# A change to a kernel

A Trainium2 kernel in Tile for eight cores. Each change is traced through the code before it is run; then its result is given, and at the end why.

## The inputs

From the reference program:

~~~python
kernel_name = 'mk_prb_d1_jaxref_r4_21e582'
~~~

The reference program's inputs, by name, type and shape, before any split over the cores:

~~~text
L0_attn_x: bfloat16 [4, 1024, 256]
L0_attn_Wq: bfloat16 [256, 256]
L0_attn_bq: bfloat16 [256]
L0_attn_Wk: bfloat16 [256, 256]
L0_attn_bk: bfloat16 [256]
L0_attn_Wv: bfloat16 [256, 256]
L0_attn_bv: bfloat16 [256]
L0_attn_Wo: bfloat16 [256, 256]
L0_attn_bo: bfloat16 [256]
L0_ffn_Wr: bfloat16 [256, 8]
L0_ffn_W1: bfloat16 [8, 256, 1024]
L0_ffn_b1: bfloat16 [8, 1024]
L0_ffn_W2: bfloat16 [8, 1024, 256]
L0_ffn_b2: bfloat16 [8, 256]
~~~

## The kernel

This version passes the check below.

~~~python
from collections import deque
import numpy as np
import ml_dtypes
from contextlib import ExitStack
from concourse import mybir
import concourse.bass as bass
F32 = mybir.dt.float32
BF = mybir.dt.bfloat16
I32 = mybir.dt.int32
U32 = mybir.dt.uint32
ACT = mybir.ActivationFunctionType
ALU = mybir.AluOpType
AX = mybir.AxisListType
ET = mybir.EngineType
GROUPS = [list(range(8))]
ALL8 = ("core_a", "core_b", "hbm")
N_A = 40
BOUND = (70.0 * 16.0) ** 2
def input_shard_spec():
    return {
        "L0_ffn_W1": (ALL8, None, None),
        "L0_ffn_b1": (ALL8, None),
        "L0_ffn_W2": (ALL8, None, None),
        "L0_ffn_b2": (ALL8, None),
    }
def _constants():
    b = ml_dtypes.bfloat16
    p = np.arange(128)
    ident = np.eye(128)
    upper = (p[:, None] < p[None, :]).astype(np.float32)
    iota = np.broadcast_to(p[None, :], (128, 128))
    perm = np.zeros((2, 128, 128))
    for a in range(2):
        for j in range(4):
            for i in range(16):
                perm[a, (2 * j + a) * 16 + i, 32 * j + i] = 1.0
    m = np.arange(32)
    blk = (p[:, None] // 16 == m[None, :] // 4).astype(np.float32)
    col = np.broadcast_to(np.arange(32)[None, :], (128, 32))
    row = np.broadcast_to(p[:, None], (128, 32))
    cb = np.concatenate([ident, upper, iota, perm[0], perm[1], blk, col, row], axis=1)
    cf = np.zeros((128, 96), np.float32)
    par = (p % 32) // 16
    quad = p // 32
    for a in range(2):
        cf[:, a] = par == a
        cf[:, 2 + a] = (par != a) & (p % 16 < 2)
        for s in range(2):
            cf[:, 4 + 2 * a + s] = (par == a) & (quad % 2 == s)
        for s in range(4):
            cf[:, 8 + 4 * a + s] = (par == a) & (quad == s)
    for k in range(5):
        cf[:, 16 + 7 * k:23 + 7 * k] = np.arange(1, 8)[None, :] * 2.0 ** (12 - 3 * k)
    inv = 1.0 / 10000.0 ** (np.arange(0, 16, 2, dtype=np.float32) / np.float32(16))
    fr = np.arange(1024, dtype=np.float32)[:, None] * inv[None, :]
    fr = np.repeat(fr, 2, axis=1).T
    cos = np.cos(fr)
    sin = np.sin(fr)
    sin[0::2] *= -1.0
    rope = np.stack([cos, sin], axis=1)
    rope = np.concatenate([rope, rope[:, :, :512]], axis=2)
    rope = np.tile(rope, (8, 1, 1))
    return cb.astype(b), cf, rope.astype(b)
def kernel(tc, ins, outs):
    nc = tc.nc
    V, S, P, T, D = nc.vector, nc.scalar, nc.gpsimd, nc.tensor, nc.sync
    x_all = ins["L0_attn_x"][:, :, :].flatten_outer_dims()
    cb_np, cf_np, rope_np = _constants()
    cb_d = nc.inline_tensor(cb_np, name="k_cb")
    cf_d = nc.inline_tensor(cf_np, name="k_cf")
    rope_d = nc.inline_tensor(rope_np, name="k_rope")
    pid = D.partition_id()
    half = pid % 2
    NOSYNC = mybir.DependencyInfo(mybir.DependencyClass.NoSync, mybir.DependencyReason.DATA)
    with ExitStack() as es:
        sb = es.enter_context(tc.sbuf_pool(name="sb", bufs=1))
        wk = es.enter_context(tc.sbuf_pool(name="wk", bufs=3))
        nmp = es.enter_context(tc.sbuf_pool(name="nm", bufs=1))
        pp = es.enter_context(tc.sbuf_pool(name="pp", bufs=8))
        dr = es.enter_context(tc.tile_pool(name="dr", bufs=1, space=bass.MemoryType.DRAM))
        psS = es.enter_context(tc.psum_pool(name="psS", bufs=2))
        psA = es.enter_context(tc.psum_pool(name="psA", bufs=1))
        psM = es.enter_context(tc.psum_pool(name="psM", bufs=2))
        psC = es.enter_context(tc.psum_pool(name="psC", bufs=1))
        x8 = sb.tile([128, 8, 256], BF, name="x8")
        cb = sb.tile([128, 768], BF, name="cb")
        ident, upper, iota = cb[:, 0:128], cb[:, 128:256], cb[:, 256:384]
        perm = [cb[:, 384:512], cb[:, 512:640]]
        blk = cb[:, 640:672]
        wr = sb.tile([128, 2, 8], BF, name="wr")
        W = {nm: sb.tile([128, 2, 256], BF, name="w_" + nm) for nm in ("Wq", "Wk", "Wv")}
        WS = {nm: sb.tile([128, 2, 256], BF, name="ws_" + nm) for nm in ("Wq", "Wk")}
        brow = sb.tile([3, 256], BF, name="brow")
        brs = sb.tile([3, 256], BF, name="brs")
        rope = sb.tile([128, 2, 1024], BF, name="rope")
        cf = sb.tile([128, 96], F32, name="cf")
        bos = sb.tile([1, 2, 256], BF, name="bos")
        wo = sb.tile([128, 2, 256], BF, name="wo")
        w1 = sb.tile([128, 2, 1024], BF, name="w1")
        w2 = sb.tile([128, 8, 256], BF, name="w2")
        b1h = sb.tile([128, 8], BF, name="b1h")
        mhalf = sb.tile([128, 4], F32, name="mhalf")
        ones = sb.tile([128, 128], BF, name="ones")
        mv = sb.tile([128, 8, 2], F32, name="mv")
        rstd = sb.tile([128, 8], F32, name="rstd")
        nmr = sb.tile([128, 8], F32, name="nmr")
        xn = sb.tile([128, 8, 256], BF, name="xn")
        xnT = sb.tile([128, 2, 1024], BF, name="xnT")
        xT = sb.tile([128, 2, 512], BF, name="xT")
        warm = sb.tile([128, 2], F32, name="warm")
        bc = sb.tile([128, 2, 6], F32, name="bc")
        bvs = sb.tile([128, 2], BF, name="bvs")
        a2a_i = sb.tile([128, 8, 12], F32, name="a2a_i")
        a2a_o = sb.tile([128, 8, 12], F32, name="a2a_o")
        pay = sb.tile([128, 32, 7], BF, name="pay")
        one64 = sb.tile([128, 64], F32, name="one64")
        vv = sb.tile([128, 8, 16, 32], BF, name="vv")
        dense = dr.tile([4096, 256], BF, name="dense")
        z = sb.tile([128, 2048], BF, name="z")
        mxc = sb.tile([128, 2], F32, name="mxc")
        def wload(eng, tile, nm):
            eng.dma_start(out=tile[:], in_=ins[nm][:, :].rearrange("(c p) n -> p c n", p=128))
        def swap_pairs(copy, dst, src):
            a = src.rearrange("p (n two) -> p n two", two=2)
            o = dst.rearrange("p (n two) -> p n two", two=2)
            for i in range(2):
                copy(o[:, :, i], a[:, :, 1 - i])
        def flat(t):
            return t[:].rearrange("p c n -> p (c n)")
        def bn(t):
            st = wk.tile([128, 6], F32, name="st")
            V.bn_stats(st[:], x8[:, t, :])
            return st
        def aggr(t, st):
            V.bn_aggr(mv[:, t, :], st[:])
        def inv_std(hh):
            ve = wk.tile([128, 4], F32, name="ve")
            sl = slice(4 * hh, 4 * hh + 4)
            V.tensor_scalar(ve[:], mv[:, sl, 1], 1e-5, None, op0=ALU.add)
            P.tensor_tensor(rstd[:, sl], ve[:], mhalf[:], op=ALU.pow)
        def stats(hh):
            ts = range(4 * hh, 4 * hh + 4)
            prev = None
            for t in ts:
                st = bn(t)
                if prev is not None:
                    aggr(t - 1, prev)
                prev = st
            aggr(4 * hh + 3, prev)
            inv_std(hh)
        def neg_mean(hh, eng):
            sl = slice(4 * hh, 4 * hh + 4)
            if eng is V:
                V.scalar_tensor_tensor(nmr[:, sl], in0=mv[:, sl, 0], scalar=-1.0, in1=rstd[:, sl], op0=ALU.mult, op1=ALU.mult)
            else:
                P.tensor_tensor(nmr[:, sl], mv[:, sl, 0], rstd[:, sl], op=ALU.mult)
                P.tensor_scalar(nmr[:, sl], nmr[:, sl], -1.0, None, op0=ALU.mult)
        def xnorm(t, eng):
            eng.tensor_scalar(xn[:, t, :], x8[:, t, :], rstd[:, t:t + 1], nmr[:, t:t + 1], op0=ALU.mult, op1=ALU.add)
        def transposes(pool, tag, src, t0, copies):
            pt = pool.tile([128, 2, 512], BF, name=tag)
            for t in range(4):
                for c in range(2):
                    T.transpose(pt[:, c, 128 * t:128 * t + 128], src[:, t0 + t, 128 * c:128 * c + 128], ident)
            for c, copy in enumerate(copies):
                copy(c, pt)
        order = es.enter_context(ExitStack())
        order.enter_context(tc.manual_schedule(engines={ET.DVE, ET.Pool, ET.Activation, ET.SP}))
        if True:
            S.dma_start(out=cb[:, 0:736], in_=cb_d[:, :])
            D.dma_start(out=x8[:, 0:4, :], in_=x_all[bass.ds(pid * 512, 512), :].rearrange("(t p) d -> p t d", p=128))
            S.dma_start(out=wr[:], in_=ins["L0_ffn_Wr"][:, :].rearrange("(c p) e -> p c e", p=128))
            wload(S, W["Wq"], "L0_attn_Wq")
            wload(S, W["Wk"], "L0_attn_Wk")
            for i, nm in enumerate(("bq", "bk", "bv")):
                D.dma_start(out=brow[i:i + 1, :], in_=ins["L0_attn_" + nm][:].rearrange("(o n) -> o n", o=1))
            V.memset(warm[:], 0.0)
            P.memset(mhalf[:], -0.5)
            P.memset(ones[:], 1.0)
            P.memset(mxc[:], 0.0)
            P.memset(one64[:], 1.0)
            P.memset(z[:], 0.0)
            P.memset(vv[:, :, :, 16:32], 1.0)
            S.activation(warm[:, 0:1], warm[:, 1:2], ACT.Exp)
            D.dma_start(out=rope[:], in_=rope_d[:, :, bass.ds(half * 512, 1024)])
            D.dma_start(out=cf[:], in_=cf_d[:, :])
            D.dma_start(out=x8[:, 4:8, :], in_=x_all[bass.ds((pid // 2) * 1024 + (1 - half) * 512, 512), :].rearrange("(t p) d -> p t d", p=128))
            wload(D, W["Wv"], "L0_attn_Wv")
            D.dma_start(out=b1h[:], in_=ins["L0_ffn_b1"][0, :].rearrange("(p c) -> p c", p=128))
            D.dma_start(out=bos[:, 0, :], in_=ins["L0_attn_bo"][:].rearrange("(o n) -> o n", o=1))
            D.dma_start(out=bos[:, 1, :], in_=ins["L0_ffn_b2"][:, :])
            wload(D, wo, "L0_attn_Wo")
            D.dma_start(out=w1[:], in_=ins["L0_ffn_W1"][0, :, :].rearrange("(c p) n -> p c n", p=128))
            D.dma_start(out=w2[:], in_=ins["L0_ffn_W2"][0, :, :].rearrange("(p c) n -> p c n", p=128))
            swap_pairs(P.tensor_copy, brs[:], brow[:])
            transposes(psS, "s", x8, 0, [lambda c, pt: S.copy(xT[:], pt[:])])
            stats(0)
            swap_pairs(S.copy, flat(WS["Wq"]), flat(W["Wq"]))
            lg = psC.tile([128, 5, 8], F32, name="c")
            for t in range(4):
                for c in range(2):
                    T.matmul(lg[:, t, :], lhsT=xT[:, c, 128 * t:128 * t + 128], rhs=wr[:, c, :], start=(c == 0), stop=(c == 1))
            for c in range(2):
                T.matmul(lg[:, 4, :], lhsT=ones[:], rhs=wr[:, c, :], start=(c == 0), stop=(c == 1))
            bps = psM.tile([128, 2, 6], F32, name="m")
            for t in range(2):
                T.matmul(bps[:, t, 0:3], lhsT=brow[:, 128 * t:128 * t + 128], rhs=ident[0:3, 0:3], start=True, stop=True)
                T.matmul(bps[:, t, 3:6], lhsT=brs[:, 128 * t:128 * t + 128], rhs=ident[0:3, 0:3], start=True, stop=True)
            b48 = [128, 4, 8]
            b84 = [128, 8, 4]
            csum = wk.tile([128, 1, 8], F32, name="csum")
            lo = sb.tile([128, 4, 8], F32, name="lo")
            mx = wk.tile([128, 4], F32, name="mx")
            sm = wk.tile([128, 4], F32, name="sm")
            rc = wk.tile([128, 4], F32, name="rc")
            ex = sb.tile([128, 4, 8], F32, name="ex")
            V.tensor_copy(csum[:], lg[:, 4:5, :])
            V.tensor_tensor(lo[:], csum[:].to_broadcast(b48), mv[:, 0:4, 0:1].to_broadcast(b48), op=ALU.mult)
            V.tensor_tensor(lo[:], lg[:, 0:4, :], lo[:], op=ALU.subtract)
            neg_mean(0, V)
            V.tensor_tensor(lo[:], lo[:], rstd[:, 0:4].unsqueeze(2).to_broadcast(b48), op=ALU.mult)
            P.tensor_copy(a2a_i[:, :, 4:8], rstd[:, 0:4].unsqueeze(1).to_broadcast(b84))
            P.tensor_copy(a2a_i[:, :, 8:12], nmr[:, 0:4].unsqueeze(1).to_broadcast(b84))
            xnorm(0, V)
            V.tensor_reduce(mx[:], lo[:], axis=AX.X, op=ALU.max)
            xnorm(1, V)
            V.tensor_tensor(lo[:], lo[:], mx[:].unsqueeze(2).to_broadcast(b48), op=ALU.subtract)
            S.activation(ex[:], lo[:], ACT.Exp)
            xnorm(2, V)
            xnorm(3, V)
            V.tensor_reduce(sm[:], ex[:], axis=AX.X, op=ALU.add)
            S.copy(bc[:], bps[:])
            swap_pairs(S.copy, flat(WS["Wk"]), flat(W["Wk"]))
            V.reciprocal(rc[:], sm[:])
            V.tensor_tensor(a2a_i[:, :, 0:4].rearrange("p e t -> p t e"), ex[:], rc[:].unsqueeze(2).to_broadcast(b48), op=ALU.mult)
            transposes(psS, "s", xn, 0, [lambda c, pt: S.copy(xnT[:, 0, 0:512], pt[:, 0, :]), lambda c, pt: V.tensor_copy(xnT[:, 1, 0:512], pt[:, 1, :])])
            with tc.collective(replica_groups=GROUPS, shared_outs=[a2a_o[:]], sems=1) as cc:
                (r,) = cc.sems
                inc = cc.remote_dma_broadcast_einops(a2a_o[:], a2a_i[:], remote_sem=r, rearrange="R p S f -> S p R f")
                cc.wait_inc(r, inc, acquire=[a2a_o[:]])
            stats(1)
            neg_mean(1, P)
            for t in range(4, 8):
                xnorm(t, P)
            for i in range(4):
                D.dma_start(out=dense[:].rearrange("(p q) d -> p (q d)", p=128)[:, i * 2048:(i + 1) * 2048], in_=z[:])
        NS = [4, 2, 4, 2]
        kg = [sb.tile([128, 1024], BF, name="kg%d" % g) for g in range(4)]
        qs = [sb.tile([128, NS[g], 512], BF, name="qs%d" % g) for g in range(4)]
        qf = [sb.tile([128, 512], BF, name="qf%d" % t) for t in range(2)]
        kf = [sb.tile([128, 1024], BF, name="kf%d" % t) for t in range(2)]
        tt = {}
        def proj(nm, t, sl, pool, act=False):
            n = sl.stop - sl.start
            if pool is psS:
                pab = psS.tile([128, 2, 512], F32, name="s")
                pa, pb = pab[:, 0, 0:n], pab[:, 1, 0:n]
            elif n == 256:
                pab = psM.tile([128, 2, 256], F32, name="m")
                pa, pb = pab[:, 0, :], pab[:, 1, :]
            else:
                pa = psM.tile([128, 512], F32, name="m")[:]
                pb = psM.tile([128, 512], F32, name="m")[:]
            for wt, ps in ((W["W" + nm], pa), (WS["W" + nm], pb)):
                for c in range(2):
                    T.matmul(ps, lhsT=wt[:, c, 128 * t:128 * t + 128], rhs=xnT[:, c, sl], start=(c == 0), stop=(c == 1))
            t1 = wk.tile([128, 512], BF, name="t1")[:, 0:n]
            t2 = wk.tile([128, 512], BF, name="t2")[:, 0:n]
            i = "qkv".index(nm)
            tt[nm] = (t1, t2)
            for k, (ps, to) in enumerate(((pa, t1), (pb, t2))):
                bias = bc[:, t, 3 * k + i:3 * k + i + 1]
                if act:
                    S.activation(to, ps, ACT.Identity, bias=bias)
                    V.tensor_tensor(to, to, rope[:, k, sl], op=ALU.mult)
                else:
                    V.scalar_tensor_tensor(to, in0=ps, scalar=bias, in1=rope[:, k, sl], op0=ALU.add, op1=ALU.mult)
                yield
        def kproj(t, hh, pool, eng, act=False):
            sl = slice(512 * hh, 512 * hh + 512)
            yield from proj("k", t, sl, pool, act)
            t1, t2 = tt["k"]
            eng.tensor_tensor(kf[t][:, sl], t1, t2, op=ALU.add)
            for a in range(2):
                eng.tensor_scalar(kg[2 * t + a][:, sl], kf[t][:, sl], cf[:, a:a + 1], cf[:, 2 + a:3 + a], op0=ALU.mult, op1=ALU.add)
        def qproj(t, qb, pool, eng):
            sl = slice(256 * qb, 256 * qb + 256)
            yield from proj("q", t, sl, pool)
            t1, t2 = tt["q"]
            eng.tensor_tensor(qf[t][:, sl], t1, t2, op=ALU.add)
            for a in range(2):
                g = 2 * t + a
                for s in range(NS[g]):
                    c = (8 + 4 * a + s) if NS[g] == 4 else (4 + 2 * a + s)
                    eng.tensor_scalar(qs[g][:, s, sl], qf[t][:, sl], cf[:, c:c + 1], None, op0=ALU.mult)
        def vproj(k2):
            ps = psM.tile([128, 2, 256], F32, name="m")
            for i in range(2):
                for c in range(2):
                    T.matmul(ps[:, i, :], lhsT=xnT[:, c, 128 * (2 * k2 + i):128 * (2 * k2 + i) + 128], rhs=W["Wv"][:, c, :], start=(c == 0), stop=(c == 1))
            V.tensor_copy(vv[:, 2 * k2:2 * k2 + 2, :, 0:16], ps[:].rearrange("p k (h i) -> p k h i", h=16))
            yield
        queue = deque()
        def fill(n=1):
            while n > 0 and queue:
                if next(queue[0][1], queue) is queue:
                    queue.popleft()
                else:
                    n -= 1
        def ensure(*keys):
            while any(k == key for k, _ in queue for key in keys):
                fill()
        def run(g):
            for _ in g:
                pass
        oT = [[sb.tile([128, 2, 256], BF, name="oT%d%d" % (qb, t)) for t in range(2)] for qb in range(2)]
        shuf = [16 + i % 16 for i in range(32)]
        state = {"last": None, "acc": None, "n": 0}
        pend = deque()
        ALLU = [(0, 2 * t + a, kc) for t in range(2) for kc in range(8) for a in range(2)]
        ALLU += [(1, a, kc) for kc in range(8) for a in range(2)]
        ALLU += [(1, 2 + a, kc) for a in range(2) for kc in range(8)]
        def scores(qb, g, kc):
            ensure(("k", g // 2, kc // 4), ("q", g // 2, qb))
            s = psS.tile([128, 4, 256], F32, name="s")
            for b in range(2):
                lo_, hi_ = (0, 128) if NS[g] == 4 else (64 * b, 64 * b + 64)
                sl = slice(2 * b, 2 * b + 2) if NS[g] == 4 else slice(0, 2)
                T.matmul(s[:, 2 * b:2 * b + 2, :], lhsT=kg[g][lo_:hi_, 128 * kc:128 * kc + 128], rhs=qs[g][lo_:hi_, sl, 256 * qb:256 * qb + 256], start=True, stop=True)
            p = pp.tile([128, 4, 256], BF, name="p")
            state["last"] = S.activation(p[:], s[:], ACT.Exp, scale=0.0625)
            pend.append((qb, g, kc, p))
        def pv(redo=False):
            qb, g, kc, p = pend.popleft()
            ensure(("v", kc // 2))
            t, a = g // 2, g % 2
            if a == 0 and kc == 0 and not redo:
                state["acc"] = psA.tile([128, 2, 256], F32, name="acc")
            acc = state["acc"]
            for j in range(4):
                i = T.matmul(acc[32 * j:32 * j + 32, a, :], lhsT=vv[:, kc, 8 * t + 2 * j + a, :], rhs=p[:, j, :], start=(a == 0 and kc == 0), stop=(kc == 7), skip_group_check=True)
                if kc == 0 and a == 0:
                    state[j] = i
                if kc == 0 and a == 1:
                    tc.add_manual_dep(i.ins, state[j].ins.name, NOSYNC, reason="the bank's first write clears its flags")
            if kc == 7 and (qb, t) == (1, 1):
                run(normalise(qb, t, acc, a, a + 1))
            elif kc == 7 and a == 1:
                g = normalise(qb, t, acc, 0, 2)
                if redo or qb == 1:
                    run(g)
                else:
                    queue.appendleft((("n", qb, t), g))
        def normalise(qb, t, acc, a0, a1):
            n = 256 * (a1 - a0)
            accs = nmp.tile([128, 512], F32, name="accs")
            rs = nmp.tile([128, 512], F32, name="rs")
            r32 = nmp.tile([128, 512], F32, name="r32")
            src = acc[:, a0:a1, :].rearrange("p a n -> p (a n)")
            if n == 512:
                V.tensor_copy(accs[:, 0:n], src)
                src = accs[:, 0:n]
                yield
            V.stream_shuffle(rs[:, 0:n], src, mask=shuf)
            yield
            for c in range(0, n, 128):
                V.reciprocal(r32[:, c:c + 128], rs[:, c:c + 128])
                yield
            V.tensor_tensor(oT[qb][t][:, a0:a1, :].rearrange("p a n -> p (a n)"), src, r32[:, 0:n], op=ALU.mult)
            yield
        def att(n=1, redo=False):
            for _ in range(n):
                if state["n"] == len(ALLU):
                    return
                scores(*ALLU[state["n"]])
                state["n"] += 1
                if len(pend) >= 4:
                    pv(redo)
                    pv(redo)
        def flush(redo=False):
            while pend:
                pv(redo)
        run(kproj(0, 0, psS, V, act=True))
        run(qproj(0, 0, psS, V))
        att(1)
        transposes(psM, "m", xn, 4, [lambda c, pt: S.copy(xnT[:, :, 512:1024], pt[:])])
        att(1)
        todo = (("v", 0), ("k", 0, 1), ("v", 1), ("v", 2), ("q", 1, 0), ("k", 1, 0), ("v", 3), ("k", 1, 1), ("q", 0, 1), ("q", 1, 1))
        for key in todo:
            if key[0] == "v":
                queue.append((key, vproj(key[1])))
            else:
                queue.append((key, (kproj if key[0] == "k" else qproj)(key[1], key[2], psM, P)))
        sc = sb.tile([128, 8, 4], F32, name="sc")
        V.tensor_copy(sc[:], a2a_o[:, :, 0:4])
        scv = sc[:].rearrange("p r t -> p (r t)")
        hi_i = sb.tile([128, 32], I32, name="hi_i")
        lo_i = sb.tile([128, 32], I32, name="lo_i")
        V.tensor_single_scalar(hi_i[:], scv.bitcast(I32), 15, op=ALU.logical_shift_right)
        V.tensor_single_scalar(lo_i[:], scv.bitcast(I32), 32767, op=ALU.bitwise_and)
        key1 = sb.tile([128, 32], F32, name="key1")
        V.tensor_copy(key1[:], hi_i[:])
        key2 = sb.tile([128, 32], F32, name="key2")
        V.tensor_copy(key2[:], lo_i[:])
        b732 = [128, 7, 32]
        def search(key, name):
            thr = sb.tile([128, 1], F32, name=name)
            V.memset(thr[:], 0.0)
            for k in range(5):
                st = cf[:, 16 + 7 * k:23 + 7 * k]
                ge = wk.tile(b732, BF, name="ge")
                V.scalar_tensor_tensor(ge[:], in0=key[:].unsqueeze(1).to_broadcast(b732), scalar=thr[:], in1=st.unsqueeze(2).to_broadcast(b732), op0=ALU.subtract, op1=ALU.is_ge)
                cnt = wk.tile([128, 7], BF, name="cnt")
                with nc.allow_low_precision("counts up to 32 are exact in bf16"):
                    V.tensor_reduce(cnt[:], ge[:], axis=AX.X, op=ALU.add)
                tot = psC.tile([128, 7], F32, name="c")
                T.matmul(tot[:], lhsT=ones[:], rhs=cnt[:], start=True, stop=True)
                fill()
                att(2)
                junk = wk.tile([128, 7], F32, name="junk")
                n = wk.tile([128, 1], F32, name="n")
                V.tensor_scalar(junk[:], tot[:], 1023.5, None, op0=ALU.is_ge, op1=ALU.add, accum_out=n[:])
                V.scalar_tensor_tensor(thr[:], in0=n[:], scalar=float(2 ** (12 - 3 * k)), in1=thr[:], op0=ALU.mult, op1=ALU.add)
            return thr
        pay3 = pay[:].rearrange("p (r t) k -> p r t k", r=8)
        P.tensor_copy(pay[:, :, 0], cb[:, 704:736])
        P.tensor_copy(pay[:, :, 1], cb[:, 672:704])
        P.tensor_copy(pay3[:, :, :, 2], a2a_o[:, :, 0:4])
        for k in range(2):
            src = a2a_o[:, :, 4 + 4 * k:8 + 4 * k]
            P.tensor_copy(pay3[:, :, :, 3 + 2 * k], src)
            P.tensor_tensor(pay3[:, :, :, 4 + 2 * k], src, pay3[:, :, :, 3 + 2 * k], op=ALU.subtract)
        h_t = search(key1, "h_t")
        dlt = sb.tile([128, 32], F32, name="dlt")
        V.tensor_scalar(dlt[:], key1[:], h_t[:], 1.0, op0=ALU.subtract, op1=ALU.min)
        V.tensor_scalar(dlt[:], dlt[:], -1.0, 32768.0, op0=ALU.max, op1=ALU.mult)
        V.tensor_tensor(key2[:], key2[:], dlt[:], op=ALU.add)
        l_t = search(key2, "l_t")
        ind = sb.tile([128, 2, 32], BF, name="ind")
        V.tensor_scalar(ind[:, 0, :], key2[:], l_t[:], None, op0=ALU.is_gt)
        V.tensor_scalar(ind[:, 1, :], key2[:], l_t[:], None, op0=ALU.is_equal)
        indf = ind[:].rearrange("p a c -> p (a c)")
        pf = psC.tile([128, 2, 64], F32, name="c")
        T.matmul(pf[:, 0, :], lhsT=upper, rhs=indf, start=True, stop=True)
        T.matmul(pf[:, 1, :], lhsT=ones[:], rhs=indf, start=True, stop=True)
        cs = sb.tile([128, 64], F32, name="cs")
        fill()
        att(2)
        V.tensor_tensor_scan(cs[:], one64[:], pf[:, 1, :], initial=0.0, op0=ALU.mult, op1=ALU.add)
        V.tensor_tensor(cs[:], cs[:], pf[:, 1, :], op=ALU.subtract)
        V.tensor_tensor(cs[:], cs[:], pf[:, 0, :], op=ALU.add)
        V.scalar_tensor_tensor(cs[:], in0=cs[:], scalar=-4096.0, in1=indf, op0=ALU.add, op1=ALU.mult)
        posi = sb.tile([128, 32], I32, name="posi")
        V.scalar_tensor_tensor(posi[:], in0=cs[:, 0:32], scalar=4096.0, in1=cs[:, 32:64], op0=ALU.add, op1=ALU.add)
        pl_i = sb.tile([128, 2, 32], I32, name="pl_i")
        V.tensor_single_scalar(pl_i[:, 0, :], posi[:], 127, op=ALU.bitwise_and)
        V.tensor_single_scalar(pl_i[:, 1, :], posi[:], 7, op=ALU.logical_shift_right)
        fill()
        att(1)
        plf = sb.tile([128, 2, 32], BF, name="plf")
        V.tensor_copy(plf[:], pl_i[:])
        ohh = sb.tile([128, 32, 8], BF, name="ohh")
        V.tensor_tensor(ohh[:], plf[:, 1, :].unsqueeze(2).to_broadcast([128, 32, 8]), iota[:, 0:8].unsqueeze(1).to_broadcast([128, 32, 8]), op=ALU.is_equal)
        rhs = sb.tile([128, 32, 7, 8], BF, name="rhs")
        idp = psC.tile([128, 56], F32, name="c")
        for q in range(4):
            cs8 = slice(8 * q, 8 * q + 8)
            b88 = [128, 8, 7, 8]
            V.tensor_tensor(rhs[:, cs8], pay[:, cs8].unsqueeze(3).to_broadcast(b88), ohh[:, cs8].unsqueeze(2).to_broadcast(b88), op=ALU.mult)
            oh = wk.tile([128, 8, 128], BF, name="oh")
            b8 = [128, 8, 128]
            V.tensor_tensor(oh[:], plf[:, 0, cs8].unsqueeze(2).to_broadcast(b8), iota.unsqueeze(1).to_broadcast(b8), op=ALU.is_equal)
            fill()
            att(2)
            for i in range(8):
                c = 8 * q + i
                T.matmul(idp[:], lhsT=oh[:, i, :], rhs=rhs[:, c, :, :].rearrange("p k h -> p (k h)"), start=(c == 0), stop=(c == 31))
        ids = sb.tile([128, 7, 8], F32, name="ids")
        V.tensor_copy(ids[:], idp[:].rearrange("p (k h) -> p k h", k=7))
        tok = sb.tile([128, 8], U32, name="tok")
        V.scalar_tensor_tensor(tok[:], in0=ids[:, 1, :], scalar=128.0, in1=ids[:, 0, :], op0=ALU.mult, op1=ALU.add)
        gat = ids[:, 2, :]
        rn = sb.tile([128, 2, 8], F32, name="rn")
        V.tensor_tensor(rn[:], ids[:, 3:7:2, :], ids[:, 4:7:2, :], op=ALU.add)
        xs = [sb.tile([128, 256], BF, name="xs%d" % s) for s in range(8)]
        XT = sb.tile([128, 2, 1024], BF, name="XT")
        for s in range(8):
            P.indirect_dma_start(out=xs[s][:], out_offset=None, in_=x_all, in_offset=bass.IndirectOffsetOnAxis(ap=tok[:, s:s + 1], axis=0))
        fill(2)
        att(2)
        nk = psM.tile([128, 512], F32, name="m")
        nq = psM.tile([64, 512], F32, name="m")
        for t in range(2):
            for hh in range(2):
                sq = wk.tile([128, 512], BF, name="sq")
                P.tensor_tensor(sq[:], kf[t][:, 512 * hh:512 * hh + 512], kf[t][:, 512 * hh:512 * hh + 512], op=ALU.mult)
                o = 64 * t + 32 * hh
                T.matmul(nk[o:o + 32, :], lhsT=blk, rhs=sq[:], start=True, stop=True)
            sq = wk.tile([128, 512], BF, name="sq")
            P.tensor_tensor(sq[:], qf[t][:], qf[t][:], op=ALU.mult)
            T.matmul(nq[32 * t:32 * t + 32, :], lhsT=blk, rhs=sq[:], start=True, stop=True)
        V.tensor_reduce(mxc[:, 0:1], nk[:], axis=AX.X, op=ALU.max)
        V.tensor_reduce(mxc[0:64, 1:2], nq[:], axis=AX.X, op=ALU.max)
        mxb = sb.tile([128, 2], BF, name="mxb")
        V.tensor_scalar(mxb[:], mxc[:], 1e18, None, op0=ALU.min)
        mt = psM.tile([1, 2, 128], F32, name="m")
        for i in range(2):
            T.matmul(mt[:, i, :], lhsT=mxb[:, i:i + 1], rhs=ident, start=True, stop=True)
        m2 = sb.tile([1, 2], F32, name="m2")
        V.tensor_reduce(m2[:], mt[:], axis=AX.X, op=ALU.max)
        flag = sb.tile([1, 1], I32, name="flag")
        V.tensor_scalar(flag[:], m2[:, 0:1], m2[:, 1:2], BOUND, op0=ALU.mult, op1=ALU.is_gt)
        b1s = sb.tile([128, 8], F32, name="b1s")
        V.tensor_copy(b1s[:], b1h[:])
        hT = sb.tile([128, 8, 1024], BF, name="hT")
        rsb = sb.tile([128, 8, 4, 256], BF, name="rsb")
        def prep(s):
            xg = wk.tile([128, 256], BF, name="xg")
            V.tensor_scalar(xg[:], xs[s][:], rn[:, 0, s:s + 1], rn[:, 1, s:s + 1], op0=ALU.mult, op1=ALU.add)
            pt = psM.tile([128, 2, 128], BF, name="m")
            for c in range(2):
                T.transpose(pt[:, c, :], xg[:, 128 * c:128 * c + 128], ident)
            V.tensor_copy(XT[:, :, 128 * s:128 * s + 128], pt[:])
        P.tensor_copy(bvs[:], bc[:, :, 2])
        for s in range(8):
            prep(s)
            fill(2)
            if state["n"] < N_A:
                att(1)
        while queue:
            fill()
        att(N_A - state["n"])
        flush()
        while queue:
            fill()
        fl = nc.values_load(flag[0:1, 0:1], engines=[ET.PE, ET.Activation, ET.DVE], min_val=0, max_val=1)
        order.close()
        with tc.If(fl > 0):
            for g in range(4):
                a, ns = g % 2, NS[g]
                for qt in range(4):
                    mxr = wk.tile([128, 4], F32, name="mxr")
                    for j in range(4):
                        s = psS.tile([128, 1024], F32, name="s")
                        lo_, hi_ = (0, 128) if ns == 4 else (64 * (j // 2), 64 * (j // 2) + 64)
                        for h in range(2):
                            T.matmul(s[:, 512 * h:512 * h + 512], lhsT=qs[g][lo_:hi_, j % ns, 128 * qt:128 * qt + 128], rhs=kg[g][lo_:hi_, 512 * h:512 * h + 512], start=True, stop=True)
                        V.tensor_reduce(mxr[:, j:j + 1], s[:], axis=AX.X, op=ALU.max)
                    neg = wk.tile([128, 4, 2], BF, name="neg")
                    V.tensor_scalar(neg[:, :, 0], mxr[:], -1.0, None, op0=ALU.mult)
                    V.scalar_tensor_tensor(neg[:, :, 1], in0=mxr[:], scalar=-1.0, in1=neg[:, :, 0], op0=ALU.mult, op1=ALU.subtract)
                    for s_ in range(ns):
                        pad = wk.tile([128, 4, 32], BF, name="pad")
                        V.memset(pad[:], 0.0)
                        o = 16 * (1 - a)
                        V.tensor_copy(pad[:, s_::ns, o:o + 2], neg[:, s_::ns, :])
                        tr = psM.tile([128, 128], F32, name="m")
                        T.matmul(tr[:], lhsT=pad[:].rearrange("p j i -> p (j i)"), rhs=ident, start=True, stop=True)
                        sl = qs[g][:, s_, 128 * qt:128 * qt + 128]
                        V.tensor_tensor(sl, sl, tr[:], op=ALU.add)
            state["n"] = 0
            att(N_A, redo=True)
            flush(redo=True)
        resid = sb.tile([128, 4, 256], F32, name="resid")
        cvec = sb.tile([128, 256], F32, name="cvec")
        wog = sb.tile([128, 4, 256], BF, name="wog")
        def residual():
            cps = psM.tile([128, 256], F32, name="m")
            for c in range(2):
                T.matmul(cps[:], lhsT=bvs[:, c:c + 1].to_broadcast([128, 128]), rhs=wo[:, c, :], start=(c == 0), stop=False)
            T.matmul(cps[:], lhsT=ones[0:1, :], rhs=bos[:, 0, :], start=False, stop=True)
            V.tensor_copy(cvec[:], cps[:])
            for t in range(4):
                P.tensor_tensor(resid[:, t, :], cvec[:], x8[:, t, :], op=ALU.add)
            for t in range(2):
                ps = psM.tile([128, 2, 256], F32, name="m")
                for a in range(2):
                    T.matmul(ps[:, a, :], lhsT=perm[a], rhs=wo[:, t, :], start=True, stop=True)
                V.tensor_copy(wog[:, 2 * t:2 * t + 2, :], ps[:])
        def ffn_up():
            prev = state["last"]
            for c in range(8):
                u = psS.tile([128, 1024], F32, name="s")
                for h in range(2):
                    for k in range(2):
                        T.matmul(u[:, 512 * h:512 * h + 512], lhsT=w1[:, k, c:1024:8], rhs=XT[:, k, 512 * h:512 * h + 512], start=(k == 0), stop=(k == 1))
                i = S.activation(hT[:, c, :], u[:], ACT.Gelu, bias=b1s[:, c:c + 1])
                tc.add_manual_dep(i.ins, prev.ins.name, NOSYNC, reason="table order")
                prev = i
            return prev
        scat = []
        def down(s):
            y = psM.tile([128, 256], F32, name="m")
            for c in range(8):
                T.matmul(y[:], lhsT=hT[:, c, 128 * s:128 * s + 128], rhs=w2[:, c, :], start=(c == 0), stop=False)
            T.matmul(y[:], lhsT=ones[0:1, :], rhs=bos[:, 1, :], start=False, stop=True)
            ys = sb.tile([128, 256], BF, name="ys%d" % s)
            V.tensor_scalar(ys[:], y[:], gat[:, s:s + 1], None, op0=ALU.mult)
            i = P.indirect_dma_start(out=dense[:], out_offset=bass.IndirectOffsetOnAxis(ap=tok[:, s:s + 1], axis=0), in_=ys[:], in_offset=None)
            for q in scat:
                tc.declare_no_dep(i.ins, q.ins, reason="slots hold distinct tokens")
            scat.append(i)
        def combine():
            with tc.collective(replica_groups=GROUPS, shared_outs=[rsb[:]], shared_ins=[dense[:]], sems=1) as cc:
                (r,) = cc.sems
                inc = cc.remote_dma_broadcast_einops(rsb[:], dense[:], remote_sem=r, rearrange="R (S t p) n -> S p R t n", sizes=dict(t=4, p=128))
                cc.wait_inc(r, inc, acquire=[rsb[:]])
        fps = {}
        def out_pre(qb):
            ps = psM.tile([128, 2, 256], F32, name="m")
            fps[qb] = ps
            for i in range(2):
                for r in range(8):
                    T.matmul(ps[:, i, :], lhsT=ident, rhs=rsb[:, r, 2 * qb + i, :], start=(i == 0 and r == 0), stop=False, skip_group_check=True)
        of = outs[0][:, :, :].flatten_outer_dims().rearrange("(r t p) d -> p r t d", r=8, t=4, p=128)
        def out_post(qb):
            ps = fps[qb]
            for t in range(2):
                for a in range(2):
                    for i in range(2):
                        T.matmul(ps[:, i, :], lhsT=oT[qb][t][:, a, 128 * i:128 * i + 128], rhs=wog[:, 2 * t + a, :], start=False, stop=(t == 1 and a == 1), skip_group_check=True)
            fin = sb.tile([128, 2, 256], BF, name="fin%d" % qb)
            V.tensor_tensor(fin[:], ps[:], resid[:, 2 * qb:2 * qb + 2, :], op=ALU.add)
            every = sb.tile([128, 8, 512], BF, name="every%d" % qb)
            with tc.collective(replica_groups=GROUPS, shared_outs=[every[:]], sems=1) as cc:
                (r,) = cc.sems
                inc = cc.remote_dma_broadcast_einops(every[:], fin[:].rearrange("p t d -> p (t d)"), remote_sem=r, repeat="R p f -> S p R f")
                cc.wait_inc(r, inc, acquire=[every[:]])
            for r in range(8):
                (D if r % 2 else S).dma_start(out=of[:, r, 2 * qb:2 * qb + 2], in_=every[:, r, :].rearrange("p (t d) -> p t d", t=2))
        state["glast"] = ffn_up()
        def unit():
            first = state["n"] == N_A
            scores(*ALLU[state["n"]])
            state["n"] += 1
            if first:
                tc.add_manual_dep(state["last"].ins, state["glast"].ins.name, NOSYNC, reason="table order")
            if len(pend) >= 4:
                pv()
                pv()
        for s in range(8):
            unit()
            down(s)
        combine()
        unit()
        unit()
        residual()
        while state["n"] < len(ALLU):
            unit()
        out_pre(0)
        out_post(0)
        out_pre(1)
        flush()
        out_post(1)
~~~

## The check

Each version is built for the chip and then run in the instruction-level simulator with its race detector on. The run must end, and the outputs must be finite and agree with the reference within bounds. A version can fail by a data race, a semaphore race, a deadlock, NaN or inf, wrong values, a read of memory that it has not written, or a refusal by the build. The simulator fills memory that was never written with NaN and refuses most reads of bytes that still belong to an earlier tile. Tile gives a tile its slot at its first write; tiles of one tag take their slots in the order in which the code first writes them, while other ready work may be reordered; a deadlock over slots is found when the kernel is built. The race detector takes semaphore waits and drains, with what follows from them, as order. Queue order serves between TensorE's matmuls and transposes, except in the row-tile case below; on another engine it does not order a compute instruction's write after an earlier compute instruction's read, whatever the distance. It also counts as data races, when nothing orders them, two engines on one PSUM bank and 32-partition quadrant, reads included; two matmuls from different row tiles of one tiling mode into one bank and quadrant; and two Pool instructions in which different Q7 cores both read or both write the same 16 partitions, the cores being counted from each operand's start partition. A wait on an engine's compute instruction covers its earlier compute instructions. Most reads of SBUF or PSUM bytes last written under another tensor's name are refused, padding included.

## Change 1, to the kernel above

~~~diff
--- before.py
+++ after.py
@@ -14,7 +14,8 @@
 ET = mybir.EngineType
 GROUPS = [list(range(8))]
 ALL8 = ("core_a", "core_b", "hbm")
-N_A = 40
+GELU_AT = 40
+N_A = 52
 BOUND = (70.0 * 16.0) ** 2
 def input_shard_spec():
     return {
@@ -244,9 +245,10 @@
                 xnorm(t, P)
             for i in range(4):
                 D.dma_start(out=dense[:].rearrange("(p q) d -> p (q d)", p=128)[:, i * 2048:(i + 1) * 2048], in_=z[:])
-        NS = [4, 2, 4, 2]
+        def ns(g, qb):
+            return 4 if g % 2 == 0 and qb == 0 else 2
         kg = [sb.tile([128, 1024], BF, name="kg%d" % g) for g in range(4)]
-        qs = [sb.tile([128, NS[g], 512], BF, name="qs%d" % g) for g in range(4)]
+        qs = [sb.tile([128, ns(g, 0), 512], BF, name="qs%d" % g) for g in range(4)]
         qf = [sb.tile([128, 512], BF, name="qf%d" % t) for t in range(2)]
         kf = [sb.tile([128, 1024], BF, name="kf%d" % t) for t in range(2)]
         tt = {}
@@ -290,9 +292,12 @@
             eng.tensor_tensor(qf[t][:, sl], t1, t2, op=ALU.add)
             for a in range(2):
                 g = 2 * t + a
-                for s in range(NS[g]):
-                    c = (8 + 4 * a + s) if NS[g] == 4 else (4 + 2 * a + s)
-                    eng.tensor_scalar(qs[g][:, s, sl], qf[t][:, sl], cf[:, c:c + 1], None, op0=ALU.mult)
+                for s in range(ns(g, qb)):
+                    c = (8 + 4 * a + s) if ns(g, qb) == 4 else (4 + 2 * a + s)
+                    if eng is V:
+                        V.tensor_scalar(qs[g][:, s, sl], qf[t][:, sl], cf[:, c:c + 1], None, op0=ALU.mult)
+                    else:
+                        eng.tensor_scalar(qs[g][:, s, sl], qf[t][:, sl], cf[:, c:c + 1], cf[:, 95:96], op0=ALU.mult, op1=ALU.add)
         def vproj(k2):
             ps = psM.tile([128, 2, 256], F32, name="m")
             for i in range(2):
@@ -324,8 +329,8 @@
             ensure(("k", g // 2, kc // 4), ("q", g // 2, qb))
             s = psS.tile([128, 4, 256], F32, name="s")
             for b in range(2):
-                lo_, hi_ = (0, 128) if NS[g] == 4 else (64 * b, 64 * b + 64)
-                sl = slice(2 * b, 2 * b + 2) if NS[g] == 4 else slice(0, 2)
+                lo_, hi_ = (0, 128) if ns(g, qb) == 4 else (64 * b, 64 * b + 64)
+                sl = slice(2 * b, 2 * b + 2) if ns(g, qb) == 4 else slice(0, 2)
                 T.matmul(s[:, 2 * b:2 * b + 2, :], lhsT=kg[g][lo_:hi_, 128 * kc:128 * kc + 128], rhs=qs[g][lo_:hi_, sl, 256 * qb:256 * qb + 256], start=True, stop=True)
             p = pp.tile([128, 4, 256], BF, name="p")
             state["last"] = S.activation(p[:], s[:], ACT.Exp, scale=0.0625)
@@ -344,13 +349,16 @@
                 if kc == 0 and a == 1:
                     tc.add_manual_dep(i.ins, state[j].ins.name, NOSYNC, reason="the bank's first write clears its flags")
             if kc == 7 and (qb, t) == (1, 1):
+                ensure(*[k for k, _ in queue if k[0] == "n"])
                 run(normalise(qb, t, acc, a, a + 1))
             elif kc == 7 and a == 1:
                 g = normalise(qb, t, acc, 0, 2)
-                if redo or qb == 1:
+                if redo:
                     run(g)
                 else:
-                    queue.appendleft((("n", qb, t), g))
+                    ensure(*[k for k, _ in queue if k[0] == "n"])
+                    next(g)
+                    queue.append((("n", qb, t), g))
         def normalise(qb, t, acc, a0, a1):
             n = 256 * (a1 - a0)
             accs = nmp.tile([128, 512], F32, name="accs")
@@ -385,7 +393,7 @@
         att(1)
         transposes(psM, "m", xn, 4, [lambda c, pt: S.copy(xnT[:, :, 512:1024], pt[:])])
         att(1)
-        todo = (("v", 0), ("k", 0, 1), ("v", 1), ("v", 2), ("q", 1, 0), ("k", 1, 0), ("v", 3), ("k", 1, 1), ("q", 0, 1), ("q", 1, 1))
+        todo = (("v", 0), ("k", 0, 1), ("v", 1), ("q", 1, 0), ("v", 2), ("k", 1, 0), ("v", 3), ("k", 1, 1), ("q", 0, 1), ("q", 1, 1))
         for key in todo:
             if key[0] == "v":
                 queue.append((key, vproj(key[1])))
@@ -416,11 +424,12 @@
                 tot = psC.tile([128, 7], F32, name="c")
                 T.matmul(tot[:], lhsT=ones[:], rhs=cnt[:], start=True, stop=True)
                 fill()
-                att(2)
+                att(1)
                 junk = wk.tile([128, 7], F32, name="junk")
                 n = wk.tile([128, 1], F32, name="n")
                 V.tensor_scalar(junk[:], tot[:], 1023.5, None, op0=ALU.is_ge, op1=ALU.add, accum_out=n[:])
                 V.scalar_tensor_tensor(thr[:], in0=n[:], scalar=float(2 ** (12 - 3 * k)), in1=thr[:], op0=ALU.mult, op1=ALU.add)
+                att(1)
             return thr
         pay3 = pay[:].rearrange("p (r t) k -> p r t k", r=8)
         P.tensor_copy(pay[:, :, 0], cb[:, 704:736])
@@ -486,30 +495,7 @@
         XT = sb.tile([128, 2, 1024], BF, name="XT")
         for s in range(8):
             P.indirect_dma_start(out=xs[s][:], out_offset=None, in_=x_all, in_offset=bass.IndirectOffsetOnAxis(ap=tok[:, s:s + 1], axis=0))
-        fill(2)
-        att(2)
-        nk = psM.tile([128, 512], F32, name="m")
-        nq = psM.tile([64, 512], F32, name="m")
-        for t in range(2):
-            for hh in range(2):
-                sq = wk.tile([128, 512], BF, name="sq")
-                P.tensor_tensor(sq[:], kf[t][:, 512 * hh:512 * hh + 512], kf[t][:, 512 * hh:512 * hh + 512], op=ALU.mult)
-                o = 64 * t + 32 * hh
-                T.matmul(nk[o:o + 32, :], lhsT=blk, rhs=sq[:], start=True, stop=True)
-            sq = wk.tile([128, 512], BF, name="sq")
-            P.tensor_tensor(sq[:], qf[t][:], qf[t][:], op=ALU.mult)
-            T.matmul(nq[32 * t:32 * t + 32, :], lhsT=blk, rhs=sq[:], start=True, stop=True)
-        V.tensor_reduce(mxc[:, 0:1], nk[:], axis=AX.X, op=ALU.max)
-        V.tensor_reduce(mxc[0:64, 1:2], nq[:], axis=AX.X, op=ALU.max)
-        mxb = sb.tile([128, 2], BF, name="mxb")
-        V.tensor_scalar(mxb[:], mxc[:], 1e18, None, op0=ALU.min)
-        mt = psM.tile([1, 2, 128], F32, name="m")
-        for i in range(2):
-            T.matmul(mt[:, i, :], lhsT=mxb[:, i:i + 1], rhs=ident, start=True, stop=True)
-        m2 = sb.tile([1, 2], F32, name="m2")
-        V.tensor_reduce(m2[:], mt[:], axis=AX.X, op=ALU.max)
-        flag = sb.tile([1, 1], I32, name="flag")
-        V.tensor_scalar(flag[:], m2[:, 0:1], m2[:, 1:2], BOUND, op0=ALU.mult, op1=ALU.is_gt)
+        P.tensor_copy(bvs[:], bc[:, :, 2])
         b1s = sb.tile([128, 8], F32, name="b1s")
         V.tensor_copy(b1s[:], b1h[:])
         hT = sb.tile([128, 8, 1024], BF, name="hT")
@@ -521,46 +507,6 @@
             for c in range(2):
                 T.transpose(pt[:, c, :], xg[:, 128 * c:128 * c + 128], ident)
             V.tensor_copy(XT[:, :, 128 * s:128 * s + 128], pt[:])
-        P.tensor_copy(bvs[:], bc[:, :, 2])
-        for s in range(8):
-            prep(s)
-            fill(2)
-            if state["n"] < N_A:
-                att(1)
-        while queue:
-            fill()
-        att(N_A - state["n"])
-        flush()
-        while queue:
-            fill()
-        fl = nc.values_load(flag[0:1, 0:1], engines=[ET.PE, ET.Activation, ET.DVE], min_val=0, max_val=1)
-        order.close()
-        with tc.If(fl > 0):
-            for g in range(4):
-                a, ns = g % 2, NS[g]
-                for qt in range(4):
-                    mxr = wk.tile([128, 4], F32, name="mxr")
-                    for j in range(4):
-                        s = psS.tile([128, 1024], F32, name="s")
-                        lo_, hi_ = (0, 128) if ns == 4 else (64 * (j // 2), 64 * (j // 2) + 64)
-                        for h in range(2):
-                            T.matmul(s[:, 512 * h:512 * h + 512], lhsT=qs[g][lo_:hi_, j % ns, 128 * qt:128 * qt + 128], rhs=kg[g][lo_:hi_, 512 * h:512 * h + 512], start=True, stop=True)
-                        V.tensor_reduce(mxr[:, j:j + 1], s[:], axis=AX.X, op=ALU.max)
-                    neg = wk.tile([128, 4, 2], BF, name="neg")
-                    V.tensor_scalar(neg[:, :, 0], mxr[:], -1.0, None, op0=ALU.mult)
-                    V.scalar_tensor_tensor(neg[:, :, 1], in0=mxr[:], scalar=-1.0, in1=neg[:, :, 0], op0=ALU.mult, op1=ALU.subtract)
-                    for s_ in range(ns):
-                        pad = wk.tile([128, 4, 32], BF, name="pad")
-                        V.memset(pad[:], 0.0)
-                        o = 16 * (1 - a)
-                        V.tensor_copy(pad[:, s_::ns, o:o + 2], neg[:, s_::ns, :])
-                        tr = psM.tile([128, 128], F32, name="m")
-                        T.matmul(tr[:], lhsT=pad[:].rearrange("p j i -> p (j i)"), rhs=ident, start=True, stop=True)
-                        sl = qs[g][:, s_, 128 * qt:128 * qt + 128]
-                        V.tensor_tensor(sl, sl, tr[:], op=ALU.add)
-            state["n"] = 0
-            att(N_A, redo=True)
-            flush(redo=True)
         resid = sb.tile([128, 4, 256], F32, name="resid")
         cvec = sb.tile([128, 256], F32, name="cvec")
         wog = sb.tile([128, 4, 256], BF, name="wog")
@@ -628,27 +574,89 @@
                 cc.wait_inc(r, inc, acquire=[every[:]])
             for r in range(8):
                 (D if r % 2 else S).dma_start(out=of[:, r, 2 * qb:2 * qb + 2], in_=every[:, r, :].rearrange("p (t d) -> p t d", t=2))
+        att(2)
+        for s in range(8):
+            prep(s)
+            fill(1)
+            if state["n"] < GELU_AT - 2:
+                att(1)
+        nk = psM.tile([128, 512], F32, name="m")
+        nq = psM.tile([64, 512], F32, name="m")
+        for t in range(2):
+            for hh in range(2):
+                sq = wk.tile([128, 512], BF, name="sq")
+                P.tensor_tensor(sq[:], kf[t][:, 512 * hh:512 * hh + 512], kf[t][:, 512 * hh:512 * hh + 512], op=ALU.mult)
+                o = 64 * t + 32 * hh
+                T.matmul(nk[o:o + 32, :], lhsT=blk, rhs=sq[:], start=True, stop=True)
+            sq = wk.tile([128, 512], BF, name="sq")
+            P.tensor_tensor(sq[:], qf[t][:], qf[t][:], op=ALU.mult)
+            T.matmul(nq[32 * t:32 * t + 32, :], lhsT=blk, rhs=sq[:], start=True, stop=True)
+        while state["n"] < GELU_AT:
+            att(1)
+            fill(1)
         state["glast"] = ffn_up()
-        def unit():
-            first = state["n"] == N_A
-            scores(*ALLU[state["n"]])
-            state["n"] += 1
-            if first:
+        while queue:
+            fill()
+        V.tensor_reduce(mxc[:, 0:1], nk[:], axis=AX.X, op=ALU.max)
+        V.tensor_reduce(mxc[0:64, 1:2], nq[:], axis=AX.X, op=ALU.max)
+        mxb = sb.tile([128, 2], BF, name="mxb")
+        V.tensor_scalar(mxb[:], mxc[:], 1e18, None, op0=ALU.min)
+        mt = psM.tile([1, 2, 128], F32, name="m")
+        for i in range(2):
+            T.matmul(mt[:, i, :], lhsT=mxb[:, i:i + 1], rhs=ident, start=True, stop=True)
+        m2 = sb.tile([1, 2], F32, name="m2")
+        V.tensor_reduce(m2[:], mt[:], axis=AX.X, op=ALU.max)
+        flag = sb.tile([1, 1], I32, name="flag")
+        V.tensor_scalar(flag[:], m2[:, 0:1], m2[:, 1:2], BOUND, op0=ALU.mult, op1=ALU.is_gt)
+        for s in range(8):
+            att(1)
+            if s == 0:
                 tc.add_manual_dep(state["last"].ins, state["glast"].ins.name, NOSYNC, reason="table order")
-            if len(pend) >= 4:
-                pv()
-                pv()
-        for s in range(8):
-            unit()
             down(s)
+            fill()
+        residual()
         combine()
-        unit()
-        unit()
-        residual()
+        while state["n"] < N_A:
+            att(1)
+            fill()
+        flush()
+        while queue:
+            fill()
+        fl = nc.values_load(flag[0:1, 0:1], engines=[ET.PE, ET.Activation, ET.DVE], min_val=0, max_val=1)
+        order.close()
+        with tc.If(fl > 0):
+            for g in range(4):
+                a = g % 2
+                for qt in range(4):
+                    m = ns(g, qt // 2)
+                    mxr = wk.tile([128, 4], F32, name="mxr")
+                    for j in range(4):
+                        s = psS.tile([128, 1024], F32, name="s")
+                        lo_, hi_ = (0, 128) if m == 4 else (64 * (j // 2), 64 * (j // 2) + 64)
+                        for h in range(2):
+                            T.matmul(s[:, 512 * h:512 * h + 512], lhsT=qs[g][lo_:hi_, j % m, 128 * qt:128 * qt + 128], rhs=kg[g][lo_:hi_, 512 * h:512 * h + 512], start=True, stop=True)
+                        V.tensor_reduce(mxr[:, j:j + 1], s[:], axis=AX.X, op=ALU.max)
+                    neg = wk.tile([128, 4, 2], BF, name="neg")
+                    V.tensor_scalar(neg[:, :, 0], mxr[:], -1.0, None, op0=ALU.mult)
+                    V.scalar_tensor_tensor(neg[:, :, 1], in0=mxr[:], scalar=-1.0, in1=neg[:, :, 0], op0=ALU.mult, op1=ALU.subtract)
+                    for s_ in range(m):
+                        pad = wk.tile([128, 4, 32], BF, name="pad")
+                        V.memset(pad[:], 0.0)
+                        o = 16 * (1 - a)
+                        V.tensor_copy(pad[:, s_::m, o:o + 2], neg[:, s_::m, :])
+                        tr = psM.tile([128, 128], F32, name="m")
+                        T.matmul(tr[:], lhsT=pad[:].rearrange("p j i -> p (j i)"), rhs=ident, start=True, stop=True)
+                        sl = qs[g][:, s_, 128 * qt:128 * qt + 128]
+                        V.tensor_tensor(sl, sl, tr[:], op=ALU.add)
+            state["n"] = 0
+            att(N_A, redo=True)
+            flush(redo=True)
         while state["n"] < len(ALLU):
-            unit()
+            att(1)
         out_pre(0)
         out_post(0)
         out_pre(1)
         flush()
+        while queue:
+            fill()
         out_post(1)
~~~

### Trace

1. Hunks in order.
   - `N_A` goes from 40 to 52, with `GELU_AT = 40` added.
   - `NS` becomes `ns(g, qb)`: 4 only for even g with qb 0. The shapes of `qs` stay 4, 2, 4, 2.
   - Pool `qs` writes gain a second scalar, `cf[:, 95:96]`.
   - `scores` picks slots and row ranges by qb.
   - `pv` drains earlier "n" entries, starts `normalise` at once and appends the rest to the queue.
   - `todo` swaps ("v", 2) and ("q", 1, 0).
   - `search` moves one `att(1)` later.
   - The nk/nq block (psM "m"), the flag, the If and `bvs` move. `ffn_up`, `down`, `residual` and `combine` now come before the If, under `manual_schedule`.

2. New operand `cf[:, 95:96]`: who writes it? `cf` is [128, 96], loaded whole by `D.dma_start(out=cf[:], ...)`. In `cf_np` the last filled column is 16+7*4+6 = 50, so column 95 is 0.0. The operation is q*mask + 0. Both pointer scalars are F32 [128, 1], the form `kproj` uses on Pool. In and out start at partition 0, so each Q7 core stays on its own partitions.

3. `ns` for even g, qb 1. The writer uses c = 4 + 2a + s, s in 0..1, the mask `(par == a) & (quad % 2 == s)`. The reader takes rows 64b..64b+63 and slots 0:2, so head j = 2b+s, as for odd g. Slots 2 and 3 at qb 1 are never written. Are they read? `sl` is `slice(0, 2)` there, and the redo uses `j % m` and `range(m)` with m = ns(g, qt // 2). For qt = 0, 1 m is 4; for qt = 2, 3 it is 2. No unwritten read. The two row tiles b=0 and b=1 write `s[:, 0:2]` and `s[:, 2:4]`, 2 KiB each, so different banks. Nothing in the body assigns `ns` locally any more (`a = g % 2`), so the name resolves to the function.

4. Does nk/nq holding both psM slots deadlock? nk and nq are written, then come `att`, `fill`, `ffn_up` and `while queue: fill()`, and only then the `tensor_reduce` reads. DVE is in manual order, so any projection still queued would need an "m" tile whose release sits later on DVE. The queue must be counted.
   - The yields are 1 for each of four v and 2 for each of six k/q: 16. A 17th fill finishes the last entry.
   - Explicit fills before the gather: 10 in the two searches, 1 after pf, 1 after posi, 4 in the q loop, 16 in all.
   - att counts: 2 at first, 20 in the searches gives 22, then 24, 25, 33; `att(2)` gives 35.

5. "n" (0,0) is appended when unit 15 is popped, at n = 18, behind the todo entries. Unit 31 is popped at n = 34 (pops go two at a time at even n: 30 and 31). There `ensure(*[k for k, _ in queue if k[0] == "n"])` runs the queue from the front until n(0,0) is gone, which finishes every projection. So at nk the queue holds at most n(0,1), which uses no PSUM after its copy. `ffn_up` and `scores` use psS, `pv` psA. The deadlock does not form. The same count shows all of `kf` and `qf`, q(1,1) included, written before `sq` reads them.

6. prep loop: `att(1)` while n < 38 gives 38; the next loop gives 40. Remaining yields of n(0,1) are 1 + 4 + 1 = 6, against 8 fills. psM takes pt tiles in turn, each read by the `V.tensor_copy` in `prep`; then nk and nq, then mt after the reduces, then the y tiles, then cps and ps. Each earlier tile's reader comes before the next need in DVE order.

7. `normalise` with bufs=1 tiles. `next(g)` emits `V.tensor_copy(accs...)`, the last read of that acc. The next acc begins at the following pv, so psA's single slot frees in order. A second `accs` copy comes only after the previous "n" is exhausted. For (1,0), unit 47 is popped at n = 50, ensure runs, the copy is emitted, then fills finish it. For (1,1) a full ensure precedes `run`. No generator calls `fill`, so no reentry.

8. ACT order and psS: s39, u0..u7, s40 and on, in the same order as tile first writes. Gelu needs `XT`, written by all eight `prep` calls, and `b1s`. `glast` precedes the first later Exp; the manual edge agrees with ACT's order. There are 8 pp slots against at most four pending p, so no starvation.

9. Partial state at the If. n runs 40, 48 after the `down` loop, then 52. At 52 units 48 and 49 are popped, and `flush` pops 50 and 51: the acc of (1,1) holds kc 0..3 of a=0. In the redo `state["acc"]` is that same tile. Units 0..47 go through it, `run(g)` reads it each time, then unit 48 starts again with `start=True` and 51 ends at kc 3. Both paths leave the same partial state; unit 52 continues at (1, 2, kc 4).

10. Unit 56 (a=1, kc 0) now calls `add_manual_dep` on `state[j]`, set inside the If. Is a target inside the block accepted? The code before the change already did this: `ffn_up` ran after the If with `prev = state["last"]`, an Exp from the redo. The edge kind is the same, so it builds. The accumulator bits also hold: unit 48's start cleared the bank's bits per quadrant, and columns 256..511 stay clear until a=1 writes them. The Trainium skill's PSUM page says such a matmul without first_mm overwrites, which is the wanted result.

11. PSUM conflicts: acc is one bank, and `normalise` for (1,1) reads half 0 while PE next writes half 1. Tile orders same-bank accesses of two engines within a tensor. nk's column tiles share K=128, hence one row tile. Both are ordered.

12. `combine` before the If: does its send read everything? Eight scatters into `dense` precede it, after the zero fills from `z`, all under tracked accesses; `scat` only drops edges among scatters of distinct tokens. The receive into `rsb` ends at `wait_inc(..., acquire=[rsb[:]])`, and `out_pre` reads later. Nothing a peer must send depends on work after the wait, and all cores reach it in one order whatever their flag. `residual` reads `bvs`, copied by Pool earlier from the long-finished `bc`.

13. The flag: `flag` is written before `values_load`, and the projections behind nk and nq are complete. `qs` is modified in the If after the first pass has read it, and later units 52..63 read the modified values on the redo path, consistent with the redone partial sums. `oT[1][0]` is finished by the drain before the If or by the redo.

14. Weighing: no fault was followed to a failure. The riskiest access is the pair nk/nq held across `ffn_up` and the queue drain. It is closed by the `ensure` on "n" keys in `pv` at n = 34, which empties the projections first. Some risk remains in the builder's handling of the longer manual order and the collective inside it. The forecast is that the version passes.

Verdict before the run: it passes the check (chance of passing: 79 in 100).

### Result

The version passed the check.

## Why change 1 passed

A near version deadlocked:

~~~text
concourse.bass_interp.DeadlockException: Deadlock detected!
Tile acc_1028 (needed by I-1029, InstMatmult from kernel.py::346) is waiting for a slot of tag 'acc' (without tag= or offset=, a tile's tag is its name) of pool 'psA' (bufs=1); all of that tag's slots are held by acc_725.
Tile accs_1007 (needed by I-1010, InstTensorCopy from kernel.py::367) is waiting for a slot of tag 'accs' (without tag= or offset=, a tile's tag is its name) of pool 'nm' (bufs=1); all of that tag's slots are held by accs_690.
[cut]
~~~

From that version to this one:

~~~diff
--- before.py
+++ after.py
@@ -350,4 +350,5 @@
                     tc.add_manual_dep(i.ins, state[j].ins.name, NOSYNC, reason="the bank's first write clears its flags")
             if kc == 7 and (qb, t) == (1, 1):
+                ensure(*[k for k, _ in queue if k[0] == "n"])
                 run(normalise(qb, t, acc, a, a + 1))
             elif kc == 7 and a == 1:
@@ -356,4 +357,5 @@
                     run(g)
                 else:
+                    ensure(*[k for k, _ in queue if k[0] == "n"])
                     next(g)
                     queue.append((("n", qb, t), g))
~~~

The place most easily broken is the single-slot `accs` buffer: `nmp` has `bufs=1`, and `normalise` is run in pieces from the queue. Its first piece, `V.tensor_copy(accs[:, 0:n], src)`, is emitted at once by `next(g)`; the last read of `accs`, in the final `V.tensor_tensor`, waits in the queue behind the projections.

For (0, 0) this starts when unit 15 is popped, at n = 18. For (0, 1) it starts when unit 31 is popped, at n = 34. By then the 16 explicit fills before the gather, eight of them after n = 18, and the four that `ensure` in `pv` forces for the v entries have taken 20 yields. The projections have 16 and the entry has 6 more, so its last `V.reciprocal` and its `V.tensor_tensor` are still queued.

DVE is under `tc.manual_schedule`, so a copy emitted early cannot let later reads pass it. In the near version the copy I-1010 needs `accs_1007` while `accs_690` holds the slot, and its remaining reads come later in DVE order. The copy is also the read that frees the `acc` slot, so matmul I-1029 waits too: `acc_1028` for `acc_725`. The message names no units; by the count above, the unfinished entry is (0, 0), the copy is that of (0, 1) and the waiting matmul is that of (1, 0).

`ensure(*[k for k, _ in queue if k[0] == "n"])` before `next(g)` emits every remaining read first. The rule is slot release in a fixed engine order, shown by the message and the code. The near version gave no program.

On a chip. No chip run of this version is shown, and a pass in the simulator leaves that open.

The trace in hindsight. Steps 5 and 7 decided it: step 5 runs the `ensure` at n = 34, and step 7 draws the needed result, "A second `accs` copy comes only after the previous "n" is exhausted". The recount agrees: 16 projection yields, 16 explicit fills, n = 35 after the gather, 6 yields left in an "n" entry, unit 47 popped at n = 50.

One reason proves false, in steps 5 and 14: the `ensure` at n = 34 finishes no projection. The last one, q(1, 1), is already finished by the first fill of the q loop, so nk/nq did not depend on that line; the conclusion that their deadlock does not form stands.

Step 14 ranks nk/nq as the riskiest access; the near run broke earlier in the code, at `accs` and `acc`, and these are what the line guards. The result settles the doubt left in step 14 about the longer manual order and the collective in it, for build and simulator. Whether the simulated inputs entered the If arm is not shown, so the redo arguments of steps 9, 10 and 13 rest on the code.

To carry over. When a generator that fills a `bufs=1` tile is deferred into a queue under a manual engine order, check that all remaining reads of the previous tile are emitted before the next one's first write, and count the fills between the two.
